# A change to a kernel

A Trainium2 kernel in raw Bass. Each change is traced through the code before it is run; then its result is given, and at the end why.

## The inputs

From the reference program:

~~~python
kernel_name = 'mk_adaln_d2_jaxref_r8_8c1278'
~~~

The reference program's inputs, by name, type and shape:

~~~text
L0_attn_x: float32 [8, 256, 128]
L0_attn_W_dkv: float32 [128, 32]
L0_attn_W_uk: float32 [32, 512]
L0_attn_W_uv: float32 [32, 512]
L0_attn_W_dq: float32 [128, 64]
L0_attn_W_uq: float32 [64, 512]
L0_attn_W_qr: float32 [64, 256]
L0_attn_W_kr: float32 [128, 32]
L0_attn_W_out: float32 [512, 128]
L0_attn_idx_wq: float32 [128, 256]
L0_attn_idx_wk: float32 [128, 64]
L0_attn_idx_w: float32 [4]
L0_attn_raw_delta: float32 [16]
L0_ffn_wqkv: float32 [2, 128, 1536]
L0_ffn_q_scale: float32 [2, 64]
L0_ffn_k_scale: float32 [2, 64]
L0_ffn_wo: float32 [2, 512, 128]
L0_ffn_ln_g: float32 [2, 128]
L0_ffn_ln_b: float32 [2, 128]
L0_ffn_w1: float32 [2, 128, 682]
L0_ffn_b1: float32 [2, 682]
L0_ffn_w2: float32 [2, 341, 128]
L0_ffn_b2: float32 [2, 128]
L0_c: float32 [8, 128]
L0_wmod: float32 [128, 768]
L1_attn_W_qkv: float32 [384, 128]
L1_attn_b_qkv: float32 [384]
L1_attn_W_out: float32 [128, 128]
L1_attn_b_out: float32 [128]
L1_ffn_gate_w: float32 [16, 128]
L1_ffn_expert_bias: float32 [16]
L1_ffn_w_gate: float32 [16, 128, 128]
L1_ffn_w_up: float32 [16, 128, 128]
L1_ffn_w_down: float32 [16, 128, 128]
L1_ffn_shared_gate_w: float32 [128, 128]
L1_ffn_shared_up_w: float32 [128, 128]
L1_ffn_shared_down_w: float32 [128, 128]
L1_c: float32 [8, 128]
L1_wmod: float32 [128, 768]
~~~

## The kernel

This version passes the check below. Parts that the changes do not touch are left out, as marked.

~~~python
import math
from contextlib import ExitStack
import numpy as np
import concourse.bass as bass
from concourse import mybir
F32 = mybir.dt.float32
BF16 = mybir.dt.bfloat16
U32 = mybir.dt.uint32
ALU = mybir.AluOpType
ACT = mybir.ActivationFunctionType
AX = mybir.AxisListType
P = 128
B, L, D = 8, 256, 128
NB = 2
PASSES = B // NB
NT = NB * L // P
W = NB * L
H, DH, DR, DC, DQ = 8, 64, 32, 32, 64
IH = 4
LW, RANKS = 64, 32
GT = L - LW
GP = 4
NG = GT // GP
GF = DC + 2 * DR
WIN = 64
HID = 341
SETUP = ("weights_loaded", "cols_set", "setup_exp", "c_act_ready", "delta_ready", "delta_sin", "mod_mm", "absorb_mm",
         "setup_done", "dve_setup_step", "act_setup_step")
ACROSS = ("x_loaded", "y_stored")
HC = [128, 128, 85]
E1, TOPK = 16, 8
H1, D1 = 16, 8
WMAX = 192
EXCLUDED, FORWARD, TAKEN = -3.0e38, -1.0e30, -3.4e38
MASKED = -1.0e30
SCALE_A = float(DH + DR) ** -0.5
SCALE_1 = 1.0 / math.sqrt(D1)
ROUTE = 2.826
LN_AND_EXP = "natural_log_exp_and_others"
LN_SHIFT = 65536.0
def shape_constants():
# ... lines 42 to 50 left out
    rank = np.arange(LW, LW + RANKS).astype(f)[None, :] * np.tile(theta, 2)[:, None]
# ... lines 52 to 81 left out
    c["pick"] = np.tile(np.eye(E1, dtype=f), (3, 1))
    c["source"] = (np.arange(P)[:, None] + np.array([[0, P]])).astype(f)
    return c
class Steps:
    def __init__(self, eng, sem):
        self.eng, self.sem, self.n = eng, sem, 0
    def mark(self, ins):
        ins.then_inc(self.sem, 1)
        self.n += 1
        return self.n
    def wait(self, n=None):
        self.eng.wait_ge(self.sem, self.n if n is None else n)
    def link(self, ins):
        self.mark(ins)
        self.wait()
def program(nc, A, out, idx_scratch, score_scratch):
    ctx = ExitStack()
    with ctx:
        def sb(name, shape, dt=F32):
            return ctx.enter_context(nc.sbuf_tensor(name, shape, dt))
        done = ctx.enter_context(nc.semaphore("pass_done"))
        go = {n: ctx.enter_context(nc.semaphore("go_" + n)) for n in ("sp", "act", "dve", "pe")}
        sems = {}
        def sig(name):
            if name not in sems:
                sems[name] = ctx.enter_context(nc.semaphore(name))
            return sems[name]
        SAf = sb("SAf", [P, 4096])
        loads = []
        def weight(name, shape, src=None):
            t = sb("w_" + name, shape)
            loads.append((t[tuple(slice(None) for _ in shape)], A[name] if src is None else src))
            return t
        ident = weight("ident", [P, P])
        rank_a = weight("rank_a", [GF, RANKS])
# ... lines 117 to 216 left out
        topi = sb("topi", [P, NT, RANKS], U32)
        topb = sb("topb", [P, NT, RANKS], BF16)
        kto = sb("kto", [P, 4096])
        irel = kto[:, 1024:4096].rearrange("p (k h n) -> p k h n", k=NT, h=IH)
        hot0 = kto[:, 0:3072].bitcast(BF16)
        oTa = kto[:, 3072:4096].rearrange("p (i n) -> p i n", i=2)
        kT = kto[:, 0:2048].rearrange("p (i n) -> p i n", i=4)
        k1T, q1T = kto[:, 0:W], kto[:, W:2 * W]
        q_own = kto[:, 2 * W:6 * W].rearrange("p (s h n) -> p s h n", s=4, h=4)
        oT = kto[:, 2048:4096].rearrange("p (i n) -> p i n", i=4)
        hot1 = big[:, 0:LW * RANKS // 2].bitcast(BF16)
        wide = sb("wide", [P, GT * RANKS])
        gath = wide[0:GF, :]
        idxb = [wide[:, 3072:6144].bitcast(BF16), SAf[:, 1024:4096].bitcast(BF16)]
        og = wide[0:DC, 0:GT * H].rearrange("p (t h) -> p t h", h=H)
        qiT = wide[:, 0:1024].rearrange("p (i n) -> p i n", i=2)
        kiT = wide[:, 1024:1536]
        vt = wide[:, 0:3072].rearrange("p (b c n) -> p b c n", b=NB, c=3)
        hh = wide[:, 3072:4608].rearrange("p (c n) -> p c n", c=3)
        qk_own = [big[:, 0:1024]] + [wide[:, c:c + 1024] for c in (3072, 4096, 5120)]
        v_own = wide[:, 0:NT * H1 * 32].rearrange("p (k g j n) -> p k g j n", k=NT, g=4, j=4)
        moe_g = wide[:, 2048:3072].rearrange("p (s n) -> p s n", s=2)
        moe_h = wide[:, 3072:4096].rearrange("p (s n) -> p s n", s=2)
        PT = sb("PT", [P, 4, 512])
        qk_part = [PT[:, 2 * s:2 * s + 2, :].rearrange("p u n -> p (u n)") for s in range(2)]
        mx = sb("mx", [P, 16, H])
        nb = sb("nb", [P, 16, H])
        ls = sb("ls", [P, 16, H])
        rl = sb("rl", [P, 16, H])
        ssq = sb("ssq", [P, NT, 2 * H])
        rs = sb("rs", [P, NT, 2 * H])
        cqs = sb("cqs", [P, NT, H])
        rt = sb("rt", [P, 8, NT * E1])
        rsm = sb("rsm", [P, 4 * NT + 8 * NT])
        combT = sb("combT", [E1, W])
        ps = ctx.enter_context(nc.psum_tensor("ps", [P, 8, 512], F32))
        def pass_end(eng, name):
            eng.drain().then_inc(done, 1)
            eng.wait_ge(go[name], 1)
            eng.sem_clear(go[name])
        def cols(k):
            return slice(P * k, P * k + P)
        def bcols(b):
            return slice(L * b, L * b + L)
        def keys(T):
            return P if T == 0 else WMAX
        def key_cols(b, T):
            return slice(L * b, L * b + P) if T == 0 else slice(L * b + LW, L * b + L)
        def SA(a, T, width):
            if a < 4 and a >= 2:
                first = GT * H + (a - 2) * H * (P + RANKS)
                flat = wide[:, first:first + H * width]
            else:
                flat = SAf[:, 2048 * T:2048 * T + H * width]
            return flat.rearrange("p (h n) -> p h n", h=H)
        def bc(ap, axis, n):
            v = ap.unsqueeze(axis)
            shape = list(v.shape)
            shape[axis] = n
            return v.broadcast_to(shape)
        q_tmp = [[PT[:, 2 * s + i // 2, 256 * (i % 2):256 * (i % 2) + 256] for i in range(4)] for s in range(2)]
        comb3 = big[:, 1536:1536 + NT * 3 * E1].rearrange("p (k s e) -> p k s e", k=NT, s=3)
        comb_part = big[:, 1792:1824].bitcast(BF16)
        comb_rem = big[:, 1856:1920]
        y_tok = PT[:, 3, :].rearrange("p (k n) -> p k n", k=NT)
        combS = PT[0:3 * E1, 0, 0:W // 2].bitcast(BF16)
        ls1, rl1 = (t[:, 0:8, :].rearrange("p u h -> p (u h)") for t in (ls, rl))
        def probs1(u):
            return SAf[:, 1024 * (u % 4):1024 * (u % 4) + 1024].rearrange("p (e n) -> p e n", e=4)
        def turned_copy1(eng, u, which, done_):
            z = 2 * u + which
            eng.wait_ge(sig("l1_turned"), z + 1)
            if u >= 2:
                eng.wait_ge(sig("l1_pv"), u - 1)
            if which == 0:
                ins = eng.activation(PT[:, z % 4, :], ps[:, 4 + z % 3, :], ACT.Copy)
            else:
                ins = eng.tensor_copy(PT[:, z % 4, :], ps[:, 4 + z % 3, :])
            ins.then_inc(sig(done_), 1)
        def turn_bank(a, u):
            return (4, 5, 4, 4)[u] if a < 4 else (4, 5, 6, 4)[u]
        UNITS = {0: [(0, 0), (4, 0)], 1: [(0, 0), (0, 1), (4, 0), (4, 1)]}
        UNITS_BEFORE = [0, 2, 6, 8]
        block = ctx.enter_context(nc.Block())
        @block.sync
        def _(sp):
            for dst, src in loads:
                sp.dma_start(dst, src).then_inc(sig("weights_loaded"), 16)
            for dst, src in rows:
                n = dst.shape[-1] if len(dst.shape) == 2 else dst.shape[1] * dst.shape[2]
                flat = dst[:, :] if len(dst.shape) == 2 else dst[:, :, :].rearrange("p a n -> p (a n)")
                sp.dma_start(flat, src.to_broadcast([P, n])).then_inc(sig("weights_loaded"), 16)
            src = A["x"][0:NB, :, :].rearrange("b (t p) d -> p (b t) d", p=P)
            sp.dma_start(x_tok[:, :, :], src).then_inc(sig("x_loaded"), 16)
            sp.sem_inc(sig("y_stored"), 16)
            with sp.Fori(0, PASSES) as it:
                sp.wait_ge(sig("x_turned"), 1)
                src = A["x"][bass.ds(NB * it + NB, NB), :, :].rearrange("b (t p) d -> p (b t) d", p=P)
                sp.dma_start(x_tok[:, :, :], src).then_inc(sig("x_loaded"), 16)
                for b in range(NB):
                    sp.wait_ge(sig("top_ready"), 2 * b + 2)
                    first = LW * RANKS
                    sp.dma_start(idx_scratch[b, 0:first].rearrange("(p r) -> p r", r=RANKS),
                                 topb[LW:P, 2 * b, :]).then_inc(sig(f"idx_saved{b}"), 16)
                    sp.dma_start(idx_scratch[b, first:].rearrange("(p r) -> p r", r=RANKS),
                                 topb[:, 2 * b + 1, :]).then_inc(sig(f"idx_saved{b}"), 16)
                    sp.wait_ge(sig(f"idx_saved{b}"), 32)
                    sp.dma_start(idxb[b], idx_scratch[b:b + 1, :].to_broadcast([P, GT * RANKS]))\
                      .then_inc(sig(f"idx_spread{b}"), 16)
                def save_scores(b):
                    for n in range(3):
                        sp.wait_ge(sig("gsc_ready"), 3 * b + n + 1)
                        to = score_scratch[b, n, :].rearrange("(m q c) -> q m c", q=4, c=512)
                        sp.dma_start(to, gsc[:, n, :]).then_inc(sig("gsc_saved"), 16)
                def scores_back(b, T):
                    sp.wait_ge(sig("gsc_saved"), 48 * (b + 1))
                    sp.wait_ge(sig("hot_ready"), 2 * NB)
                    if b > 0:
                        sp.wait_ge(sig("gathT_mm"), 3 * NB)
                    for n in ([0] if T == 0 else [1, 2]):
                        p0 = LW if n == 0 else LW * (n - 1)
                        for t in range(GP):
                            own = score_scratch[b, n, :].rearrange("(t h g u r) -> t u g h r", t=GP, h=H, g=16, u=GP)
                            sp.dma_start(SA(2 * b + T, T, keys(T) + RANKS)[p0 + t:p0 + LW:GP, :, keys(T):], own[t, t])\
                              .then_inc(sig(f"gsc_back_{b}_{T}"), 16)
                def probs_out(b, T):
                    sp.wait_ge(sig("att_prob"), 2 * (2 * b + T + 1))
                    if b > 0:
                        sp.wait_ge(sig("xg_turned"), b)
                    for n in ([0] if T == 0 else [1, 2]):
                        p0 = LW if n == 0 else LW * (n - 1)
                        for t in range(GP):
                            sp.dma_start(xg[:, n, RANKS * t:RANKS * t + RANKS],
                                         SA(2 * b + T, T, keys(T) + RANKS)[p0 + t:p0 + LW:GP, :, keys(T):])\
                              .then_inc(sig(f"xg_loaded{T}"), 16)
                save_scores(0)
                scores_back(0, 0)
                scores_back(0, 1)
                save_scores(1)
                scores_back(1, 0)
                scores_back(1, 1)
                for b in range(NB):
                    for T in range(2):
                        probs_out(b, T)
                sp.wait_ge(sig("a_out"), 2 * NB)
                for i in range(3):
                    sp.dma_start(experts[:, i, :, :], A["experts"][:, i, :, :]).then_inc(sig("experts_loaded"), 16)
                sp.wait_ge(sig("y_ready"), 1)
                dst = out[bass.ds(NB * it, NB), :, :].rearrange("b (t p) d -> p (b t) d", p=P)
                sp.dma_start(dst, y_tok[:, :, :]).then_inc(sig("y_stored"), 16)
                pass_end(sp, "sp")
            sp.wait_ge(sig("y_stored"), 16)
            sp.wait_ge(sig("x_loaded"), 16)
        @block.vector
        def _(dve):
            st = Steps(dve, sig("dve_setup_step"))
            dve.memset(mean_mat[:, :], 1.0 / P).then_inc(sig("cols_set"), 1)
            dve.memset(eps_col[:, :], 1e-5).then_inc(sig("cols_set"), 1)
            dve.memset(one_col[:, :], 1.0).then_inc(sig("cols_set"), 1)
            dve.memset(shift_col[:, :], 0.5 * math.log(LN_SHIFT)).then_inc(sig("cols_set"), 1)
            st.mark(dve.memset(sh[:, :, :], 0.0))
# ... lines 378 to 429 left out
            with dve.Fori(0, PASSES) as it:
                st = Steps(dve, sig("dve_step"))
                st.link(dve.tensor_copy(mod[:, :, :], modT[:, :, bass.ds(NB * it, NB)]))
                def layernorm(n, src, modulate):
                    for b in range(NB):
                        dve.wait_ge(sig("ln_mean"), 2 * n + b + 1)
                        dve.tensor_tensor(xc[:, bcols(b)], src[:, bcols(b)], ps[:, b, 0:L], ALU.subtract)\
                           .then_inc(sig("ln_centered"), 1)
                    dve.wait_ge(sig("ln_centered"), 2 * n + 2)
                    for b in range(NB):
                        dve.wait_ge(sig("ln_rstd"), 2 * n + b + 1)
                        st.link(dve.tensor_tensor(xc[:, bcols(b)], xc[:, bcols(b)], rstd[:, bcols(b)], ALU.mult))
                        modulate(b).then_inc(sig("ln_out"), 1)
                def by_batch(c, s, dst):
                    return lambda b: dve.tensor_scalar(dst[:, bcols(b)], xc[:, bcols(b)], mod[:, c, b:b + 1],
                                                       mod[:, s, b:b + 1], ALU.mult, ALU.add)
                def tile_scores(a, T, width, mask, factor, ready=None):
                    n, off = keys(T), P * T
                    for half in range(2):
                        for bank in (2 * half, 2 * half + 1):
                            dve.wait_ge(sig("att_mm"), 4 * a + bank + 1)
                            ins = dve.tensor_tensor(SA(a, T, width)[:, 2 * bank:2 * bank + 2, 0:n],
                                                    ps[:, bank, 0:2 * n].rearrange("p (h n) -> p h n", h=2),
                                                    bc(mask[:, off:off + n], 1, 2), ALU.add)
                            ins.then_inc(sig("att_evac"), 1)
                        if ready is not None and half == 0:
                            dve.wait_ge(*ready)
                        dve.wait_ge(sig("att_evac"), 4 * a + 2 * half + 2)
                        hs = slice(4 * half, 4 * half + 4)
                        st.link(dve.tensor_reduce(mx[:, a % 4, hs], SA(a, T, width)[:, hs, :], AX.X, ALU.max))
                        if factor is None:
                            ins = dve.tensor_scalar(nb[:, a % 4, hs], mx[:, a % 4, hs], -SCALE_A, None, ALU.mult)
                        else:
                            ins = dve.scalar_tensor_tensor(nb[:, a % 4, hs], mx[:, a % 4, hs], -1.0, factor[:, hs],
                                                           ALU.mult, ALU.mult)
                        ins.then_inc(sig("att_bias"), 1)
                def tile_norm(a, T, width):
                    for half in range(2):
                        hs = slice(4 * half, 4 * half + 4)
                        dve.wait_ge(sig("att_exp"), 2 * a + half + 1)
                        st.link(dve.reciprocal(rl[:, a % 4, hs], ls[:, a % 4, hs]))
                        v = SA(a, T, width)[:, hs, :]
                        dve.tensor_tensor(v, v, bc(rl[:, a % 4, hs], 2, width), ALU.mult).then_inc(sig("att_prob"), 1)
                def tile_pt(a, T):
                    for u in range(len(UNITS[T])):
                        if u % 2:
                            dve.wait_ge(sig("pt_mm"), 12 * (a // 4) + UNITS_BEFORE[a % 4] + u + 1)
                            rows_ = P if UNITS[T][u][1] == 0 else LW
                            dve.tensor_copy(PT[0:rows_, u, :], ps[0:rows_, turn_bank(a, u), :]).then_inc(sig("pt_dve"), 1)
                dve.wait_ge(sig("xT_copied"), 1)
                layernorm(0, xT[:, :], by_batch(1, 0, hT))
# ... lines 481 to 525 left out
                        dve.wait_ge(sig("kv_split"), 5)
                    dve.tensor_scalar(hot0[:, :], idxb[b], source[:, 0:1], None, ALU.is_equal).then_inc(sig("hot_ready"), 1)
                    dve.tensor_scalar(hot1[:, :], idxb[b][:, 2 * LW * RANKS:], source[:, 1:2], None, ALU.is_equal)\
                       .then_inc(sig("hot_ready"), 1)
                    dve.wait_ge(sig("hot_ready"), 2 * b + 2)
                    if b > 0:
                        dve.wait_ge(sig("gscore_mm"), 3 * b)
                        dve.wait_ge(sig("gathT_mm"), 3 * b)
                    for g in range(12):
                        dve.wait_ge(sig("gather_mm"), 12 * b + g + 1)
                        dve.tensor_tensor(gath[:, 512 * g:512 * g + 512].rearrange("p (t r) -> p t r", r=RANKS),
                                          ps[0:GF, 5 + g % 3, :].rearrange("p (t r) -> p t r", r=RANKS),
                                          bc(rank_tab[:, :], 1, 16), ALU.mult).then_inc(sig("gath_evac"), 1)
                for a in range(2 * NB + 2):
                    b, T = a // 2, a % 2
                    if a >= 2:
                        tile_pt(a - 2, T)
                    if a < 2 * NB:
                        if T == 0:
                            st.link(dve.memset(SA(a, 0, P + RANKS)[0:LW, :, P:], MASKED))
                        tile_scores(a, T, keys(T) + RANKS, mask_a, None,
                                    (sig(f"gsc_back_{b}_{T}"), 64 * (1 + T)))
                    if 0 < a <= 2 * NB:
                        tile_norm(a - 1, 1 - T, keys(1 - T) + RANKS)
                for b in range(NB):
                    dve.wait_ge(sig("a_out"), 2 * b + 2)
                    xb = xT[:, bcols(b)]
                    st.link(dve.scalar_tensor_tensor(xb, ps[:, 6, 0:L], mod[:, 2, b:b + 1], xb, ALU.mult, ALU.add))
                    xl = xT[:, L * b + LW:L * b + L]
                    dve.scalar_tensor_tensor(xl, ps[:, 6, L:L + GT], mod[:, 2, b:b + 1], xl, ALU.mult, ALU.add)\
                       .then_inc(sig("x_updated"), 1)
                def shift(n, b):
                    f = fT[:, bcols(b)]
                    dve.tensor_copy(sh[0:64, b, :], f[0:64]).then_inc(sig("shifted"), 1)
                    dve.tensor_copy(sh[64:P, b, 1:L], f[64:P, 0:L - 1]).then_inc(sig("shifted"), 1)
                    dve.wait_ge(sig("shifted"), 4 * n + 2 * b + 2)
                dve.wait_ge(sig("x_updated"), 2)
                layernorm(1, xT[:, :], by_batch(4, 3, fT))
                for b in range(NB):
                    dve.wait_ge(sig("ln_out"), 2 + b + 1)
                    shift(0, b)
                for l in range(2):
                    def turned_queries_keys(k):
                        T, m = k % 2, NT * l + k
                        dve.wait_ge(sig("qk_squared"), m + 1)
                        v3 = lambda ap: ap.rearrange("p (s h n) -> p s h n", s=2, h=H)
                        qk = ps[:, 2 * (k % 2):2 * (k % 2) + 2, :].rearrange("p s (h n) -> p s h n", h=H)
                        own = qk_own[k]
                        r0, r1 = v3(own), v3(qk_part[k % 2])
                        if k >= 2:
                            dve.wait_ge(sig("qk_added"), m - 1)
                        tab = xtab[:, l, T, :].rearrange("p (c s n) -> p c s n", c=2, s=2)
                        hd_ = DH // 2
                        dve.tensor_tensor(r0, qk, bc(tab[:, 0, :, :], 2, H), ALU.mult).then_inc(sig("qk_parts"), 1)
                        dve.tensor_tensor(r1[:, :, :, 0:hd_], qk[:, :, :, hd_:], bc(tab[:, 1, :, 0:hd_], 2, H), ALU.mult)\
                           .then_inc(sig("qk_parts"), 1)
                        dve.tensor_tensor(r1[:, :, :, hd_:], qk[:, :, :, 0:hd_], bc(tab[:, 1, :, hd_:], 2, H), ALU.mult)\
                           .then_inc(sig("qk_parts"), 1)
                        st.link(dve.tensor_reduce(ssq[:, k, :], SAf[:, 1024 * (k % 2):1024 * (k % 2) + 1024]
                                                  .rearrange("p (h n) -> p h n", n=DH), AX.X, ALU.add))
                        dve.tensor_scalar(ssq[:, k, :], ssq[:, k, :], 1e-24, None, ALU.max).then_inc(sig("ssq_ready"), 1)
                    def normed_keys(k):
                        m = NT * l + k
                        dve.wait_ge(sig("rs_ready"), m + 1)
                        nt = nb[:, 14:16, :].rearrange("p u h -> p (u h)")
                        st.link(dve.tensor_tensor(nt, ssq[:, k, :], rs[:, k, :], ALU.mult))
                        st.link(dve.scalar_tensor_tensor(nt, nt, -0.5, rs[:, k, :], ALU.mult, ALU.mult))
                        st.link(dve.scalar_tensor_tensor(rs[:, k, :], nt, 1.5, rs[:, k, :], ALU.add, ALU.mult))
                        st.mark(dve.tensor_scalar(cqs[:, k, :], rs[:, k, 0:H], 8.0, None, ALU.mult))
                        kk = qk_own[k][:, 512:1024].rearrange("p (h n) -> p h n", h=H)
                        dve.wait_ge(sig("qk_added"), m + 1)
                        dve.tensor_tensor(kk, kk, bc(rs[:, k, H:], 2, DH), ALU.mult).then_inc(sig("qk_ready"), 1)
                    turned_queries_keys(0)
                    for k in range(NT):
                        if k + 1 < NT:
                            turned_queries_keys(k + 1)
                        normed_keys(k)
                    for k in range(NT):
                        T, a = k % 2, 4 + 4 * l + k
                        if k >= 2:
                            dve.wait_ge(sig("pt_mm"), 12 * (l + 1) + UNITS_BEFORE[k - 1])
                        if k > 1:
                            tile_pt(a - 2, T)
                        tile_scores(a, T, keys(T), mask_w, cqs[:, k, :])
                        if k > 0:
                            tile_norm(a - 1, 1 - T, keys(1 - T))
                    tile_pt(a - 1, 1 - T)
                    tile_norm(a, T, keys(T))
                    tile_pt(a, T)
                    for b in range(NB):
                        dve.wait_ge(sig("f_o"), NB * l + b + 1)
                        st.link(dve.tensor_tensor(fT[:, bcols(b)], ps[:, b, 0:L], fT[:, bcols(b)], ALU.add))
                        shift(2 * l + 1, b)
                    def affine(b):
                        return dve.tensor_scalar(hT[:, bcols(b)], xc[:, bcols(b)], ln_gb[:, l, 0:1], ln_gb[:, l, 1:2],
                                                 ALU.mult, ALU.add)
                    layernorm(2 + l, sh[:, :, :].rearrange("p b t -> p (b t)"), affine)
                    for c in range(3):
                        dve.wait_ge(sig("f_a"), 3 * l + c + 1)
                        dve.wait_ge(sig("f_gelu"), 3 * l + c + 1)
                        m = HC[c]
                        dve.scalar_tensor_tensor(hh[0:m, c, :], ps[0:m, c, :], b1[0:m, l, 0, c:c + 1], PT[0:m, c, :],
                                                 ALU.add, ALU.mult).then_inc(sig("f_hidden"), 1)
                    for b in range(NB):
                        dve.wait_ge(sig("f_down"), NB * l + b + 1)
                        f = fT[:, bcols(b)]
                        dve.scalar_tensor_tensor(f, ps[:, 6 + b, 0:L], b2[:, l:l + 1], f, ALU.add, ALU.add)\
                           .then_inc(sig("f_done"), 1)
                        dve.wait_ge(sig("f_done"), NB * l + b + 1)
                        if l == 0:
                            shift(2, b)
                        else:
                            dve.scalar_tensor_tensor(xT[:, bcols(b)], f, mod[:, 5, b:b + 1], xT[:, bcols(b)],
                                                     ALU.mult, ALU.add).then_inc(sig("x_updated"), 1)
                dve.wait_ge(sig("x_updated"), 4)
                layernorm(4, xT[:, :], by_batch(7, 6, hT))
                dve.wait_ge(sig("qk1_mm"), 2)
                dve.tensor_scalar(k1T, ps[:, 1, :], b1k[:, 0:1], None, ALU.add).then_inc(sig("k1_copied"), 1)
                for u in range(4 * NT):
                    dve.wait_ge(sig("l1_mm"), u + 1)
                    b0 = 2 * (u % 2)
                    st.link(dve.tensor_reduce(mx[:, u, 0:4].rearrange("p (g j) -> p g j", j=2),
                                              ps[:, b0:b0 + 2, :].rearrange("p g (j n) -> p g j n", j=2), AX.X, ALU.max))
                    dve.tensor_scalar(nb[:, u, 0:4], mx[:, u, 0:4], -SCALE_1, None, ALU.mult).then_inc(sig("l1_bias"), 1)
                    if u > 0:
                        turned_copy1(dve, u - 1, 1, "l1_pt_dve")
                turned_copy1(dve, u, 1, "l1_pt_dve")
                dve.wait_ge(sig("l1_exp"), 4 * NT)
                dve.reciprocal(rl1, ls1).then_inc(sig("l1_recip"), 1)
                dve.wait_ge(sig("l1_recip_wide"), 1)
                dve.wait_ge(sig("l1_pv"), 4 * NT)
                dve.tensor_tensor(hT[:, :], ps[:, 7, :], xc, ALU.mult).then_inc(sig("att1_ready"), 1)
                dve.wait_ge(sig("l1_out"), 1)
                for b in range(NB):
                    st.link(dve.tensor_scalar(xc[:, bcols(b)], ps[:, 1, bcols(b)], b1out[:, 0:1], mod[:, 8, b:b + 1],
                                              ALU.add, ALU.mult))
                    dve.tensor_tensor(xT[:, bcols(b)], xT[:, bcols(b)], xc[:, bcols(b)], ALU.add).then_inc(sig("x_updated"), 1)
                dve.wait_ge(sig("x_updated"), 6)
                layernorm(5, xT[:, :], by_batch(10, 9, hT))
                v4 = lambda ap: ap.rearrange("p (k e) -> p k e", e=E1)
                den, sc, sel, rep, msk, wgt = (rt[:, i, :] for i in range(6))
                dve.wait_ge(sig("route_exp"), 1)
                st.link(dve.tensor_scalar(den, den, 1.0, None, ALU.add))
                st.link(dve.reciprocal(sc, den))
                st.link(dve.tensor_tensor(v4(sel), v4(sc), bc(e_bias[:, :], 1, NT), ALU.add))
                for k in range(NT):
                    st.mark(dve.max(rsm[:, 8 * k:8 * k + 8], v4(sel)[:, k, :]))
                st.wait()
                for k in range(NT):
                    st.mark(dve.match_replace(v4(rep)[:, k, :], rsm[:, 8 * k:8 * k + 8], v4(sel)[:, k, :], TAKEN))
                st.wait()
                st.link(dve.tensor_tensor(msk, rep, sel, ALU.not_equal))
                st.link(dve.tensor_tensor(wgt, msk, sc, ALU.mult))
                st.link(dve.tensor_reduce(rsm[:, 32:36], v4(wgt), AX.X, ALU.add))
                st.link(dve.reciprocal(rsm[:, 36:40], rsm[:, 32:36]))
                st.link(dve.scalar_tensor_tensor(v4(comb_rem), v4(wgt), ROUTE, bc(rsm[:, 36:40], 2, E1), ALU.mult, ALU.mult))
                for s in range(3):
                    st.link(dve.tensor_copy(comb_part, comb_rem))
                    ins = dve.tensor_copy(comb3[:, :, s, :], v4(comb_part))
                    if s < 2:
                        st.mark(ins)
                        st.link(dve.tensor_tensor(comb_rem, comb_rem, comb_part, ALU.subtract))
                ins.then_inc(sig("comb_ready"), 1)
# ... lines 689 to 706 left out
        def _(act):
# ... lines 708 to 718 left out
            with act.Fori(0, PASSES) as it:
# ... lines 720 to 723 left out
                def layernorm(n):
                    for b in range(NB):
                        act.wait_ge(sig("ln_centered"), 2 * n + b + 1)
                        act.activation(sq[:, bcols(b)], xc[:, bcols(b)], ACT.Square).then_inc(sig("ln_squared"), 1)
                    for b in range(NB):
                        r = rstd[:, bcols(b)]
                        act.wait_ge(sig("ln_var"), 2 * n + b + 1)
                        st.link(act.activation(r, ps[:, 2 + b, 0:L], ACT.Ln, bias=eps_col[:, :]))
                        act.activation(r, r, ACT.Exp, scale=-0.5).then_inc(sig("ln_rstd"), 1)
                def tile_exp(a, T, width, scale):
                    for h in range(H):
                        if h % 4 == 0:
                            act.wait_ge(sig("att_bias"), 2 * a + h // 4 + 1)
                        v = SA(a, T, width)[:, h, :]
                        ins = act.activation(v, v, ACT.Exp, bias=nb[:, a % 4, h:h + 1],
                                             scale=SCALE_A if scale is None else scale[:, h:h + 1],
                                             accum_out=ls[:, a % 4, h:h + 1])
                        if h % 4 == 3:
                            ins.then_inc(sig("att_exp"), 1)
                def tile_pt(a, T):
                    for u in range(0, len(UNITS[T]), 2):
                        act.wait_ge(sig("pt_mm"), 12 * (a // 4) + UNITS_BEFORE[a % 4] + u + 1)
                        act.activation(PT[:, u, :], ps[:, turn_bank(a, u), :], ACT.Copy)\
                           .then_inc(sig("pt_act"), 1)
                def tile_out(a, dst):
                    act.wait_ge(sig("att_pv"), a + 1)
                    n = dst.shape[1]
                    act.activation(dst[:, :, cols(a % 4)], ps[:, 7, 0:n * P].rearrange("p (i n) -> p i n", i=n), ACT.Copy)\
                       .then_inc(sig("o_copied"), 1)
# ... lines 753 to 772 left out
                def split_copy(i, src, n):
                    if n > 0:
                        act.wait_ge(sig("kv_split"), n)
                    act.activation(kv_part[i][:, :, :], src, ACT.Copy).then_inc(sig("kv_split"), 1)
# ... lines 777 to 836 left out
                for a in range(2 * NB + 2):
                    T = a % 2
# ... lines 839 to 842 left out
                    if 0 < a <= 2 * NB:
                        tile_pt(a - 1, 1 - T)
                    if a >= 3 and T == 1:
                        gathered((a - 3) // 2)
                layernorm(1)
                for l in range(2):
                    def values(b, c):
                        act.wait_ge(sig("v_mm"), 6 * l + 3 * b + c + 1)
                        r = LW if c == 2 else P
                        act.activation(vt[0:r, b, c, :], ps[0:r, 4 + c % 2, :], ACT.Copy).then_inc(sig("v_copied"), 1)
                    def squares(k):
                        m = NT * l + k
                        act.wait_ge(sig("qk_mm"), m + 1)
                        if k >= 2:
                            act.wait_ge(sig("ssq_ready"), m - 1)
                        act.activation(SAf[:, 1024 * (k % 2):1024 * (k % 2) + 1024]
                                       .rearrange("p (s n) -> p s n", s=2),
                                       ps[:, 2 * (k % 2):2 * (k % 2) + 2, :], ACT.Square).then_inc(sig("qk_squared"), 1)
# ... lines 861 to 881 left out
                    for k in range(NT):
# ... lines 883 to 886 left out
                        if k > 0:
                            tile_pt(a - 1, 1 - T)
                    tile_out(a - 1, oT)
                    tile_pt(a, T)
                    tile_out(a, oT)
                    layernorm(2 + l)
# ... lines 893 to 906 left out
                        act.activation(v_own[:, k, :, j, D1 * j:D1 * j + D1], src[:, k, :, j, :], ACT.Copy)\
                           .then_inc(sig("v1_copied"), 1)
                for u in range(4 * NT):
                    act.wait_ge(sig("l1_bias"), u + 1)
                    if u >= 4:
                        act.wait_ge(sig("l1_turned"), 2 * u - 6)
                    for e in range(4):
                        ins = act.activation(probs1(u)[:, e, :], ps[:, 2 * (u % 2) + e // 2, L * (e % 2):L * (e % 2) + L],
                                             ACT.Exp, bias=nb[:, u, e:e + 1], scale=SCALE_1,
                                             accum_out=ls1[:, H1 * (u // 4) + 4 * e + u % 4:H1 * (u // 4) + 4 * e + u % 4 + 1])
                    ins.then_inc(sig("l1_exp"), 1)
                    if u > 0:
                        turned_copy1(act, u - 1, 0, "l1_pt_act")
                turned_copy1(act, u, 0, "l1_pt_act")
                act.wait_ge(sig("l1_recip_turned"), 1)
                act.activation(combT[:, :], ps[0:H1, 0, :], ACT.Copy).then_inc(sig("l1_recip_copied"), 1)
                act.wait_ge(sig("l1_recip_mm"), 1)
                act.activation(xc, ps[:, 1, :], ACT.Copy).then_inc(sig("l1_recip_wide"), 1)
                layernorm(5)
                act.wait_ge(sig("route_mm"), 1)
                act.activation(rt[:, 0, :], ps[:, 7, 0:NT * E1], ACT.Exp, scale=-1.0).then_inc(sig("route_exp"), 1)
                act.wait_ge(sig("comb_turned"), 1)
                act.activation(combS, ps[0:3 * E1, 7, :], ACT.Copy).then_inc(sig("comb_copied"), 1)
                for e in range(E1 + 1):
                    act.wait_ge(sig("e_gate"), e + 1)
                    if e >= 2:
                        act.wait_ge(sig("e_hidden"), e - 1)
                    act.activation(moe_g[:, e % 2, :], ps[:, e % 2, :], ACT.Silu).then_inc(sig("e_silu"), 1)
                act.wait_ge(sig("y_turned"), 1)
                act.activation(y_tok[:, :, :], ps[:, 7, :].rearrange("p (k n) -> p k n", k=NT), ACT.Copy).then_inc(sig("y_ready"), 1)
                pass_end(act, "act")
        @block.tensor
        def _(pe):
            mm = pe.matmul
            pe.wait_ge(sig("weights_loaded"), 16 * (len(loads) + len(rows)))
            for h in range(H):
                last = mm(ps[0:DQ, 1, DC * h:DC * h + DC], uqT[:, h, :], ukT[:, h, :], start=True, stop=True)
            last.then_inc(sig("absorb_mm"), 1)
            for h in range(H):
                last = mm(ps[0:DC, 2 + h // 4, D * (h % 4):D * (h % 4) + D], uvT[:, h, :], w_out0[:, h, :],
                          start=True, stop=True)
            last.then_inc(sig("absorb_mm"), 1)
            for h in range(H):
                q = DC * (h % 4)
                last = mm(ps[q:q + DC, 4, D * (h // 4):D * (h // 4) + D], uvT[:, h, :], w_out0[:, h, :],
                          start=True, stop=True)
            last.then_inc(sig("absorb_mm"), 1)
            mm(ps[:, 5, 0:1], w1o[:, :], b1v[:, :], start=True, stop=True).then_inc(sig("absorb_mm"), 1)
            pe.wait_ge(sig("c_act_ready"), 1)
            for j in range(12):
                last = mm(ps[:, 0, B * j:B * j + B], wmod[:, j // 6, D * (j % 6):D * (j % 6) + D], c_act[:, j // 6, :],
                          start=True, stop=True)
            last.then_inc(sig("mod_mm"), 1)
            pe.wait_ge(sig("setup_done"), 1)
            with pe.Fori(0, PASSES) as it:
                pe.wait_ge(sig("x_loaded"), 16)
                pe.sem_clear(sig("x_loaded"))
                for k in range(NT):
                    last = pe.transpose(ps[:, 0, cols(k)], x_tok[:, k, :], ident[:, :])
                last.then_inc(sig("x_turned"), 1)
                def layernorm(n, src, source=None, before=0, each=1):
                    for b in range(NB):
                        if source is not None:
                            pe.wait_ge(sig(source), before + each * (b + 1))
                        mm(ps[:, b, 0:L], mean_mat[:, :], src[:, bcols(b)], start=True, stop=True).then_inc(sig("ln_mean"), 1)
                    for b in range(NB):
                        pe.wait_ge(sig("ln_squared"), 2 * n + b + 1)
                        mm(ps[:, 2 + b, 0:L], mean_mat[:, :], sq[:, bcols(b)], start=True, stop=True).then_inc(sig("ln_var"), 1)
                    pe.wait_ge(sig("ln_out"), 2 * n + 2)
                def tile_scores(a, T, queries_of, keys_of):
                    k, n = a % 4, keys(T)
                    for h in range(H):
                        last = mm(ps[:, h // 2, n * (h % 2):n * (h % 2) + n], queries_of(h, cols(k)),
                                  keys_of(h, key_cols(k // 2, T)), start=True, stop=True)
                        if h % 2:
                            last.then_inc(sig("att_mm"), 1)
                def tile_pt(a, T, width):
                    for u, (h0, c) in enumerate(UNITS[T]):
                        first, n = (0, P) if c == 0 else (P, LW)
                        pe.wait_ge(sig("att_prob"), 2 * a + h0 // 4 + 1)
                        if u == 3 or (u == 2 and a < 4):
                            pe.wait_ge(sig("pt_act"), pt_act(a) + (2 if u == 3 and a < 4 else 1))
                        for i in range(4):
                            last = pe.transpose(ps[0:n, turn_bank(a, u), P * i:P * i + P],
                                                SA(a, T, width)[:, h0 + i, first:first + n], ident[:, :])
                        last.then_inc(sig("pt_mm"), 1)
                def pt_act(a):
                    return 6 * (a // 4) + UNITS_BEFORE[a % 4] // 2
                def tile_pv(a, T, m, lhs):
                    per = P // m
                    chunks = 1 + T
                    if a > 0:
                        pe.wait_ge(sig("o_copied"), a)
                    for h0 in range(0, H, per):
                        for c in range(chunks):
                            u = (h0 // 4) * chunks + c
                            who = "pt_act" if u % 2 == 0 else "pt_dve"
                            if h0 % 4 == 0:
                                pe.wait_ge(sig(who), pt_act(a) + u // 2 + 1)
                            n = P if c == 0 else LW
                            for h in range(h0, h0 + per):
                                q = m * (h % per)
                                last = mm(ps[q:q + m, 7, P * (h // per):P * (h // per) + P], lhs(h, c),
                                          PT[0:n, u, P * (h % 4):P * (h % 4) + P], start=(c == 0), stop=(c == chunks - 1))
                    last.then_inc(sig("att_pv"), 1)
                pe.wait_ge(sig("xT_copied"), 1)
                layernorm(0, xT[:, :])
                for w, bank, r in ((w_ki[:, :], 3, P), (w_qi[:, 0:P], 4, P), (w_qi[:, P:], 5, P), (w_dq[:, :], 2, DQ)):
                    mm(ps[0:r, bank, :], w, hT[:, :], start=True, stop=True).then_inc(sig("a_proj"), 1)
                n = DC + DR
                for k in range(NT):
                    mm(ps[:, 6, n * k:n * k + n], hT[:, cols(k)], w_kv[:, :], start=True, stop=True)
                for b in range(NB):
                    mm(ps[:, 6, n * NT + DC * b:n * NT + DC * b + DC], hT[:, L * b + LW:L * b + LW + P], w_kv[:, 0:DC],
                       start=True, stop=True)
                for b in range(NB):
                    c0 = n * NT + DC * NB + DC * b
                    last = mm(ps[0:LW, 6, c0:c0 + DC], hT[:, L * b + L - LW:L * b + L], w_kv[:, 0:DC], start=True, stop=True)
                last.then_inc(sig("kv_proj"), 1)
                pe.wait_ge(sig("a_copied"), 4)
                for k in range(NT):
                    b, T = k // 2, k % 2
                    n = LW if T == 0 else WMAX
                    if k >= 2:
                        pe.wait_ge(sig("irel"), 2 * k - 2)
                    for h in (0, 2, 1, 3):
                        r = slice(DH * (h % 2), DH * (h % 2) + DH)
                        last = mm(ps[:, 2 + 2 * (k % 2) + h % 2, n * (h // 2):n * (h // 2) + n], qiT[r, h // 2, cols(k)],
                                  kiT[r, L * b:L * b + n], start=True, stop=True)
                    last.then_inc(sig("iscore_mm"), 1)
                pe.wait_ge(sig("ka_ready"), 2)
                for k in range(NT):
                    last = pe.transpose(ps[:, 7, cols(k)], ka[:, k, :, :].rearrange("p s n -> p (s n)"), ident[:, :])
                last.then_inc(sig("kaT_turned"), 1)
                pe.wait_ge(sig("irel"), 2 * NT)
                def queries_raw(k):
                    if k >= 2:
                        pe.wait_ge(sig("q2_log"), 2 * k - 2)
                        pe.wait_ge(sig("q_latent"), 2 * k - 2)
                    mm(ps[:, k % 2, :], cqT[:, cols(k)], w_q2[:, :], start=True, stop=True).then_inc(sig("q2_mm"), 1)
                def gather(b):
                    pe.wait_ge(sig("hot_ready"), 2 * b + 2)
                    for g in range(12):
                        if 12 * b + g >= 3:
                            pe.wait_ge(sig("gath_evac"), 12 * b + g - 2)
                        terms = [(kv_part[i][:, 2 * b, :], hot0[:, 512 * g:512 * g + 512]) for i in range(3)]
                        if g >= 8:
                            terms += [(kv_part[i][:, 2 * b + 1, :], hot1[:, 512 * (g - 8):512 * (g - 8) + 512])
                                      for i in range(3)]
                        for i, (l_, r_) in enumerate(terms):
                            last = mm(ps[0:GF, 5 + g % 3, :], l_, r_, start=(i == 0), stop=(i == len(terms) - 1))
                        last.then_inc(sig("gather_mm"), 1)
                queries_raw(0)
                for k in range(NT):
                    if k == NT - 1:
                        pe.wait_ge(sig("kv_split"), 5)
                        pe.wait_ge(sig("ka_copied"), 2)
                        gather(0)
                    if k + 1 < NT:
                        queries_raw(k + 1)
                    if k > 0:
                        pe.wait_ge(sig("qa_copied"), k)
# ... lines 1069 to 1130 left out
                for a in range(2 * NB + 2):
                    T = a % 2
# ... lines 1133 to 1140 left out
                    if 0 < a <= 2 * NB:
                        if a > 1:
                            pe.wait_ge(sig("pt_act"), pt_act(a - 1))
                            pe.wait_ge(sig("pt_dve"), pt_act(a - 1))
                        tile_pt(a - 1, 1 - T, keys(1 - T) + RANKS)
                    if a >= 3 and T == 1:
                        gathered((a - 3) // 2)
                layernorm(1, xT[:, :], "x_updated", 0)
                for l in range(2):
                    def values(b, c):
                        n = 6 * l + 3 * b + c
                        if n > 0:
                            pe.wait_ge(sig("v_copied"), n)
                        pe.wait_ge(sig("shifted"), 8 * l + 2 * b + 2)
                        first, m = ((0, P), (LW, P), (L - LW, LW))[c]
                        mm(ps[0:m, 4 + c % 2, :], sh[:, b, first:first + m], wqkv[:, l, 1024:], start=True, stop=True)\
                          .then_inc(sig("v_mm"), 1)
                    def queries_keys(k):
                        m = NT * l + k
                        if k >= 2:
                            pe.wait_ge(sig("qk_parts"), 3 * (m - 1))
                            pe.wait_ge(sig("qk_squared"), m - 1)
                        pe.wait_ge(sig("shifted"), 8 * l + 2 * (k // 2) + 2)
                        x = sh[:, k // 2, P * (k % 2):P * (k % 2) + P]
                        bank = 2 * (k % 2)
                        mm(ps[:, bank, :], x, wqkv[:, l, 0:512], start=True, stop=True)
                        mm(ps[:, bank + 1, :], x, wqkv[:, l, 512:1024], start=True, stop=True).then_inc(sig("qk_mm"), 1)
# ... lines 1168 to 1189 left out
                    def values0(a, T):
                        b = (a % 4) // 2
                        tile_pv(a, T, DH, lambda h, c: vt[0:(P if c == 0 else LW), b, T + c, DH * h:DH * h + DH])
                    for k in range(NT + 2):
# ... lines 1194 to 1200 left out
                        if 0 < k <= NT:
                            pe.wait_ge(sig("pt_act"), pt_act(a - 1))
                            pe.wait_ge(sig("pt_dve"), pt_act(a - 1))
                            tile_pt(a - 1, 1 - T, keys(1 - T))
                    a = 4 + 4 * l + NT - 1
                    pe.wait_ge(sig("o_copied"), a + 1)
# ... lines 1207 to 1228 left out
                def scores1(u):
                    k = u // 4
                    pe.wait_ge(sig("q_own"), u + 1)
                    if u >= 2:
                        pe.wait_ge(sig("l1_exp"), u - 1)
                    for e in range(4):
                        last = mm(ps[:, 2 * (u % 2) + e // 2, L * (e % 2):L * (e % 2) + L], q_own[:, u % 4, e, :],
                                  k1T[:, bcols(k // 2)], start=True, stop=True)
                    last.then_inc(sig("l1_mm"), 1)
                def turn1(u):
                    pe.wait_ge(sig("l1_exp"), u + 1)
                    for z in (2 * u, 2 * u + 1):
                        if z >= 3:
                            pe.wait_ge(sig("l1_pt_act" if (z - 3) % 2 == 0 else "l1_pt_dve"), (z - 3) // 2 + 1)
                        for i in range(4):
                            e, c = 2 * (z % 2) + i // 2, i % 2
                            last = pe.transpose(ps[:, 4 + z % 3, P * i:P * i + P], probs1(u)[:, e, P * c:P * c + P], ident[:, :])
                        last.then_inc(sig("l1_turned"), 1)
                def values1(u):
                    k, g = u // 4, u % 4
                    pe.wait_ge(sig("l1_pt_act"), u + 1)
                    pe.wait_ge(sig("l1_pt_dve"), u + 1)
                    for c in range(2):
                        for e in range(4):
                            z, i = 2 * u + e // 2, 2 * (e % 2) + c
                            last = mm(ps[32 * e:32 * e + 32, 7, cols(k)], v_own[:, 2 * (k // 2) + c, e, g, :],
                                      PT[:, z % 4, P * i:P * i + P], start=(g == 0 and c == 0), stop=(g == 3 and c == 1))
                    last.then_inc(sig("l1_pv"), 1)
                pe.wait_ge(sig("k1_copied"), 1)
# ... lines 1258 to 1277 left out
                def expert_in(e):
                    s = e % 2
                    if e >= 2:
                        pe.wait_ge(sig("e_silu"), e - 1)
                    mm(ps[:, s, :], experts[:, 0, e, :], hT[:, :], start=True, stop=True).then_inc(sig("e_gate"), 1)
                    if e >= 2:
                        pe.wait_ge(sig("e_hidden"), e - 1)
                    mm(ps[:, 2 + s, :], experts[:, 1, e, :], hT[:, :], start=True, stop=True).then_inc(sig("e_up"), 1)
                def expert_weight(e):
                    if e < E1:
                        mm(ps[:, 4 + e % 2, :], bc(pick_bf[:, e], 1, P), combS, start=True, stop=True)\
                          .then_inc(sig("e_comb"), 1)
# ... lines 1290 to 1312 left out
        def _(pool):
            pool.wait_ge(sig("setup_done"), 1)
            with pool.Fori(0, PASSES) as it:
# ... lines 1316 to 1321 left out
                for k in range(NT):
                    T = k % 2
# ... lines 1324 to 1366 left out
                for i, number in enumerate(numbers):
                    if i + 1 == len(numbers) or numbers[i + 1] != number + 1:
                        pool.sem_clear(range(numbers[first], number + 1))
                        first = i + 1
                for name in sorted(go):
                    pool.sem_inc(go[name], 1)
def lay_out(a):
# ... lines 1374 to 1390 left out
    o["delta_col"] = np.tile(n["L0_attn_raw_delta"], GF // (DR // 2)).reshape(GF, 1)
# ... lines 1392 to 1418 left out
    o["experts"] = np.stack(both, 0).transpose(3, 0, 1, 2)
    return {k: np.ascontiguousarray(v) for k, v in o.items()}
def kernel(**inputs):
    import concourse.bacc as bacc
# ... lines 1423 to 1425 left out
    A = {k: nc.dram_tensor("in_" + k, v.shape, mybir.dt.from_np(v.dtype), kind="ExternalInput").ap()
         for k, v in arrays.items()}
    out = nc.dram_tensor("out_x", (B, L, D), F32, kind="ExternalOutput").ap()
    idx = nc.dram_tensor("idx_scratch", (NB, GT * RANKS), BF16, kind="Internal").ap()
    scores = nc.dram_tensor("score_scratch", (NB, 3, P * 512), F32, kind="Internal").ap()
    program(nc, A, out, idx, scores)
    r = run_bass_kernel_spmd(nc, [{"in_" + k: v for k, v in arrays.items()}], core_ids=[0])
    return r.results[0]["out_x"]
~~~

## The check

Each version is built for the chip and then run in the instruction-level simulator with its race detector on. The run must end, and the outputs must be finite and agree with the reference within bounds. A version can fail by a data race, a semaphore race, a deadlock, NaN or inf, wrong values, a read of memory that it has not written, or a refusal by the build. The simulator fills memory that was never written with NaN and refuses most reads of bytes that still belong to an earlier tile. The race detector takes semaphore waits and drains, with what follows from them, as order. Queue order serves between TensorE's matmuls and transposes, except in the row-tile case below; on another engine it does not order a compute instruction's write after an earlier compute instruction's read, whatever the distance. It also counts as data races, when nothing orders them, two engines on one PSUM bank and 32-partition quadrant, reads included; two matmuls from different row tiles of one tiling mode into one bank and quadrant; and two Pool instructions in which different Q7 cores both read or both write the same 16 partitions, the cores being counted from each operand's start partition. A wait on an engine's compute instruction covers its earlier compute instructions. Most reads of SBUF or PSUM bytes last written under another tensor's name are refused, padding included.

## Change 1, to the kernel above

~~~diff
--- before.py
+++ after.py
@@ -294,7 +294,7 @@
                 ins = eng.tensor_copy(PT[:, z % 4, :], ps[:, 4 + z % 3, :])
             ins.then_inc(sig(done_), 1)
         def turn_bank(a, u):
-            return (4, 5, 4, 4)[u] if a < 4 else (4, 5, 6, 4)[u]
+            return (4, 5, 4, 5)[u] if a < 4 else (4, 5, 6, 5)[u]
         UNITS = {0: [(0, 0), (4, 0)], 1: [(0, 0), (0, 1), (4, 0), (4, 1)]}
         UNITS_BEFORE = [0, 2, 6, 8]
         block = ctx.enter_context(nc.Block())
@@ -603,9 +603,8 @@
                     for k in range(NT):
                         T, a = k % 2, 4 + 4 * l + k
                         if k >= 2:
+                            tile_pt(a - 2, T)
                             dve.wait_ge(sig("pt_mm"), 12 * (l + 1) + UNITS_BEFORE[k - 1])
-                        if k > 1:
-                            tile_pt(a - 2, T)
                         tile_scores(a, T, keys(T), mask_w, cqs[:, k, :])
                         if k > 0:
                             tile_norm(a - 1, 1 - T, keys(1 - T))
@@ -984,8 +983,10 @@
                     for u, (h0, c) in enumerate(UNITS[T]):
                         first, n = (0, P) if c == 0 else (P, LW)
                         pe.wait_ge(sig("att_prob"), 2 * a + h0 // 4 + 1)
-                        if u == 3 or (u == 2 and a < 4):
-                            pe.wait_ge(sig("pt_act"), pt_act(a) + (2 if u == 3 and a < 4 else 1))
+                        if u == 2 and a < 4:
+                            pe.wait_ge(sig("pt_act"), pt_act(a) + 1)
+                        if u == 3:
+                            pe.wait_ge(sig("pt_dve"), pt_act(a) + 1)
                         for i in range(4):
                             last = pe.transpose(ps[0:n, turn_bank(a, u), P * i:P * i + P],
                                                 SA(a, T, width)[:, h0 + i, first:first + n], ident[:, :])
~~~

### Trace

1. The diff, in order.
 - `turn_bank`: unit 3 moves from PSUM bank 4 to bank 5, for `a < 4` and for `a >= 4`.
 - Vector, windowed attention: `tile_pt(a - 2, T)` now precedes the `pt_mm` wait at `k >= 2`.
 - Tensor `tile_pt`: unit 3 waits on `pt_dve` at `pt_act(a) + 1`. It formerly waited on `pt_act`, at +2 (`a < 4`) or +1. Unit 2 keeps its `a < 4` wait.

2. Banks. Only odd tiles have unit 3. They use 4, 5, 4, 5 for `a < 4` and 4, 5, 6, 5 afterwards. ScalarE copies units 0 and 2; VectorE copies units 1 and 3 (`if u % 2`). Does unit 3 overwrite bank 5 before unit 1 is copied? VectorE adds 1 to `pt_dve` per odd unit: one on an even tile, two on an odd tile. `pt_act(a)` is 0, 1, 3, 4 for the first four tiles, then 6, 7, 9, 10, and 12 onward. For a=1 the wait is 2: tile 0 gave 1 and tile 1's unit 1 makes 2. For a=3 it is 5, after 1+2+1=4. For a=11, `pt_act` is 16 and the wait is 17, the first odd copy of that tile. The increment is attached to the copy, so the read of bank 5 has ended. Closed.

3. Does the lost `pt_act` wait leave bank 4 exposed? With `a < 4`, unit 2 still waits for unit 0's copy, `pt_act(a) + 1`. Unit 3 no longer touches bank 4, so unit 2's copy may overlap it: different banks. The next tile starts behind `pe.wait_ge(sig("pt_act"), pt_act(a - 1))` and the matching `pt_dve` wait, which cover both copies of each parity. `tile_pv` waits for each unit it reads: for u=3, `pt_dve` at `pt_act(a) + 2`. Unit 2 in bank 6 for `a >= 4` had no wait of its own and gains no neighbour.

4. Deadlock, latent attention. In iteration 2 TensorE runs `tile_pt(1)`. Unit 3 needs VectorE's unit 1 copy, issued at iteration 3's start. Can VectorE be stuck earlier on something behind unit 3? Before it come `tile_scores(2)` and `tile_norm(1)`. Unit 3 already required `att_prob` at 2·1+1+1=4, which `tile_norm(1)` supplies last, so those are finished or independent of unit 3. VectorE then goes directly to `tile_pt(1)`; unit 1 waits `pt_mm` at 0+2+1+1=4, given before unit 3. Unit 2's wait needs only ScalarE's unit 0 copy. VectorE's unit 3 copy waits for 6 after releasing TensorE. The last odd tile, a=3, is turned in iteration 4 and copied in VectorE's iteration 5, with nothing between `tile_norm(3)` and it. No cycle.

5. Deadlock, windowed loop, l=0. At k=3, tile 1 needs `pt_mm` 12+2+1+1=16 for unit 1. The later wait is 12+`UNITS_BEFORE[2]`=18, which includes unit 3. In the former order that wait would have preceded the copy unit 3 now requires; after the move, unit 1 is copied at 16, unit 3 arrives, its copy waits 18, then the old wait is already met. At k=2, unit 1 of tile 0 waits 14, the same as the moved wait. Tile 3 follows the loop: `tile_pt(a - 1)`, `tile_norm(a)`, `tile_pt(a)`; unit 3 is released by the first copy in the last call. l=1 shifts counts by 12 and 6.

6. The earlier copy into `PT[:, 1]` at k=3: can it overwrite data that `tile_pv` of tile 0 reads? Tile 1's copy needs unit 1's transpose. In the printed loop `tile_pt` is the last item of each iteration, so `tile_pv` stands before it, in part-omitted lines; the Trainium skill says matmuls start and complete in program order. VectorE had already waited on every `qk_added`, so `qk_part` in `PT` is finished. `SA(a)` for k=3 is still overwritten only after `pt_mm` 18. This one closes as well.

7. Other users of bank 5 include `values`, which writes 4 and 5, and the printed `gather`, `turn1` and `expert_weight`; `gathered` is left out. Unit 1 occupied bank 5 in every tile already, and unit 3's copy is covered by the tile-end `pt_dve` waits and `tile_pv`'s u=3 wait. The exact lines of `gathered` and of the `values` calls are omitted and not guessed.

8. Semaphores: `pt_dve` has one incrementing engine, and each intermediate value identifies one copy. Operand shapes are unchanged: transposes of 64 rows into 512 fp32 columns fit one bank.

9. Weighing: no fault follows from the printed lines. The riskiest access is unit 3's transpose into bank 5, closed by `pe.wait_ge(sig("pt_dve"), pt_act(a) + 1)`; the cycle it could make is avoided by the moved `tile_pt`. The forecast is a pass.

Verdict before the run: it passes the check (chance of passing: 91 in 100).

### Result

The version passed the check.

## Why change 1 passed

A near version deadlocked:

~~~text
DeadlockException: Deadlock detected!
simulate(): machine quiescent with 54 timeline(s) still parked — deadlock:
  core 0 I-1837: parked on SemWait { wait: SyncWait { sync_type: semaphore, id: 155, ant_name: Some("att_bias"), wait_mode: sem_ge_imm, wait_value: Some(15), wait_reg: None }, receive_overhead_ns: 8 }
  core 0 I-3216: parked on SemWait { wait: SyncWait { sync_type: semaphore, id: 158, ant_name: Some("pt_dve"), wait_mode: sem_ge_imm, wait_value: Some(8), wait_reg: None }, receive_overhead_ns: 29 }
[cut]
~~~

From that version to this one:

~~~diff
--- before.py
+++ after.py
@@ -604,7 +604,6 @@
                         T, a = k % 2, 4 + 4 * l + k
                         if k >= 2:
+                            tile_pt(a - 2, T)
                             dve.wait_ge(sig("pt_mm"), 12 * (l + 1) + UNITS_BEFORE[k - 1])
-                        if k > 1:
-                            tile_pt(a - 2, T)
                         tile_scores(a, T, keys(T), mask_w, cqs[:, k, :])
                         if k > 0:
~~~

Making unit 3 wait on `pt_dve` ties TensorE to VectorE's copy of unit 1 in the same tile. It could most easily have broken in the windowed loop at k=3, where VectorE's `dve.wait_ge(sig("pt_mm"), 12 * (l + 1) + UNITS_BEFORE[k - 1])` asks for 12+6=18 at l=0. Tile 5's four units bring `pt_mm` to 15, 16, 17 and 18, so that wait includes unit 3. The line that keeps it right is `tile_pt(a - 2, T)` placed before the wait: the unit 1 copy needs only 16, raises `pt_dve` to 8 and releases unit 3.

The near version has the wait first. Its message shows a park on `pt_dve` at 8, which is `pt_act(5) + 1` = 7+1, TensorE's unit 3 wait for tile 5. It also shows `att_bias` at 15 = 2·7+0+1, ScalarE's first wait in `tile_exp` for tile 7, whose scores VectorE has not reached. VectorE's own park on 18 is likely among the lines cut. The deciding rule comes from the code: each engine meets its waits in program order, so a copy behind a wait cannot release that wait.

Bank 5 is safe because unit 3 starts only after the increment attached to unit 1's copy.

The trace in hindsight. The forecast was right. Step 5 decided it: it found 16 before 18 and said that in the former order the wait "would have preceded the copy unit 3 now requires", which is the near version's deadlock. Recounted, tile 5 gives 15 to 18 and unit 3 waits for `pt_dve` 8. Step 6 placed `tile_pv` in omitted lines, and step 7 left `gathered` and the `values` calls open. The pass settles these for the simulator: no race, wrong value or deadlock was met. A chip run is not run.

To carry over. When a producer gains a wait on a consumer's copy partway through a tile, check that the consumer issues that copy before any of its own waits that count the producer's later units of the same tile.
